# A change to a kernel

A Trainium2 kernel in raw Bass. Each change is traced through the code before it is run; then its result is given, and at the end why.

## The inputs

The reference program's inputs, by name, type and shape:

~~~text
x: float32 [4, 256, 256]
ctx_1024: float32 [4, 4096, 256]
mask_Bx1xSxS2_if1: int32 [4, 1, 256, 4096]
L0_xattn_Wv: float32 [16, 16]
L0_xattn_Wk: float32 [16, 16]
L0_xattn_Wq: float32 [16, 16]
L0_xattn_Wo: float32 [256, 256]
L0_xattn_bo: float32 [256]
L0_attn_Wq: float32 [256, 256]
L0_attn_bq: float32 [256]
L0_attn_Wk: float32 [256, 256]
L0_attn_bk: float32 [256]
L0_attn_Wv: float32 [256, 256]
L0_attn_bv: float32 [256]
L0_attn_Wo: float32 [256, 256]
L0_attn_bo: float32 [256]
L0_ffn_Wg: float32 [256, 8]
L0_ffn_We: float32 [256, 256]
L0_ffn_be: float32 [256]
L1_xattn_w_q: float32 [256, 256]
L1_xattn_w_k: float32 [256, 256]
L1_xattn_w_v: float32 [256, 256]
L1_attn_norm_w: float32 [256]
L1_attn_norm_b: float32 [256]
L1_attn_fwd_in_proj_w: float32 [512, 128]
L1_attn_fwd_conv_w: float32 [256, 1, 4]
L1_attn_fwd_conv_b: float32 [256]
L1_attn_fwd_x_proj_w: float32 [40, 256]
L1_attn_fwd_dt_proj_w: float32 [256, 8]
L1_attn_fwd_dt_proj_b: float32 [256]
L1_attn_fwd_A_log: float32 [256, 16]
L1_attn_fwd_D: float32 [256]
L1_attn_fwd_out_proj_w: float32 [128, 256]
L1_attn_bwd_in_proj_w: float32 [512, 128]
L1_attn_bwd_conv_w: float32 [256, 1, 4]
L1_attn_bwd_conv_b: float32 [256]
L1_attn_bwd_x_proj_w: float32 [40, 256]
L1_attn_bwd_dt_proj_w: float32 [256, 8]
L1_attn_bwd_dt_proj_b: float32 [256]
L1_attn_bwd_A_log: float32 [256, 16]
L1_attn_bwd_D: float32 [256]
L1_attn_bwd_out_proj_w: float32 [128, 256]
L1_ffn_tile_sigs: float32 [8, 256]
L1_ffn_W: float32 [8, 256, 256]
L1_ffn_b: float32 [8, 256]
~~~

## The kernel

This version passes the check below. Parts that the changes do not touch are left out, as marked.

~~~python
import math
from contextlib import ExitStack
import concourse.bass as bass
from concourse import mybir
ALU = mybir.AluOpType
ACT = mybir.ActivationFunctionType
AX = mybir.AxisListType
F32 = mybir.dt.float32
BF16 = mybir.dt.bfloat16
I32 = mybir.dt.int32
U32 = mybir.dt.uint32
P = 128
B, S, E, SK = 4, 256, 256, 4096
H, D = 16, 16
T = S // P
ROWS = B * T
C = E // P
KT = SK // P
HG = 4
# ... lines 20 to 24 left out
EX = 8
CAP = 4 * 256 // EX
VP = D + 1
class Chain:
    def __init__(self, eng, sem):
        self.eng, self.sem, self.n = eng, sem, 0
# ... lines 31 to 48 left out
    sb = lambda name, shape, dt=F32: ctx.enter_context(nc.sbuf_tensor(f"{stage}_{name}", shape, dt))
    def sem(name):
        sems.append(nc.alloc_semaphore(f"{stage}_{name}"))
        return sems[-1]
# ... lines 53 to 56 left out
LEAD = 3
FIRST_P = -(H + LEAD)
CROSS_PER = 4
GROUPS = H // HG
# ... lines 61 to 76 left out
SSM_P = [64, 72, 81, 90]
N_HALF = N_STATE // 2
# ... lines 79 to 84 stand in the diff
    m = CROSS_PER * (p - FIRST_P) + slot
    return m if m < CROSS_ITS else None
# ... lines 87 to 98 left out
def ctx_unit(p, slot, first=0):
# ... lines 100 to 116 left out
def attention(nc, a, X, ps, ident, tops, rows, wide, out):
    ctx, sb, sem = scope(nc, "attn")
    with ctx:
# ... lines 120 to 124 left out
        region = lambda i: arena[:, bounds[i]:bounds[i + 1]]
        kx = [region(i) for i in range(2)]
        vstage = region(2).rearrange("p (k j d) -> p k j d", k=KT, d=D)
        values = [region(3 + i).rearrange("p (k v) -> p k v", k=KT) for i in range(2)]
        probs = [region(5 + i).rearrange("p (j s) -> p j s", j=HG) for i in range(2)]
        qpad = region(7).rearrange("p (g s) -> p g s", g=GROUPS)
        mstage = [region(8 + i).bitcast(I32) for i in range(2)]
        early = sb("early", [P, 8832])
        late = sb("late", [P, 7232])
        def cut(tile, start, *shape):
            size = math.prod(shape)
            part = tile[:, start:start + size]
            if len(shape) == 2:
                return part.rearrange("p (a b) -> p a b", a=shape[0])
            if len(shape) == 3:
                return part.rearrange("p (a b c) -> p a b c", a=shape[0], b=shape[1])
            if len(shape) == 4:
                return part.rearrange("p (a b c d) -> p a b c d", a=shape[0], b=shape[1], c=shape[2])
            return part
# ... lines 144 to 179 left out
        accT = cut(early, 0, GROUPS, S)
# ... lines 181 to 184 left out
        ones = sb("ones", [P, P])
        general = sb("general", [P, B], I32)
# ... lines 187 to 200 stand in the diff
        rstd = sb("rstd", [P, T])
        mhalf = sb("mhalf", [P, T])
        wq = cut(early, 5760, C, GROUPS, HG, 32)
        wk = cut(early, 6784, C, GROUPS, HG, 32)
        wv = cut(early, 7808, C, E)
        wo = sb("wo", [P, C, E])
        bq = sb("bq", [P, GROUPS])
# ... lines 208 to 210 left out
        xn = cut(early, 2560, T, E)
        xnT = cut(early, 8320, C, S)
# ... lines 213 to 229 left out
        be = sb("be", [P, E])
# ... lines 231 to 249 left out
        wq2, wk2 = wqk2[:, 0], wqk2[:, 1]
        wv2 = sb("wv2", [P, C, E])
        G = sb("G", [P, C, E])
# ... lines 253 to 266 left out
        gm = wo0[:, 0, :].bitcast(I32)
        gkeep = wo0[:, 1, :]
        gneg = bo0
        gs = o_both[:].rearrange("p i (j s) -> p (i j) s", s=S)
        gM = wqk2[:].rearrange("p i c s -> p (i c) s")
        gacc = Mpad.rearrange("p c s -> p (c s)")
        gturn = sb("gturn", [P, T, HG, 32])
# ... lines 274 to 288 stand in the diff
        misc_made, misc_taken = sem("misc_made"), sem("misc_taken")
        checked, bad_ready = sem("checked"), sem("bad_ready")
        s_made, s_copied, picked, nmax_ready, e_ready = sem("s_made"), sem("s_copied"), sem("picked"), sem("nmax_ready"), sem("e_ready")
        sel_ready, pm_ready, pm_turned, pT_ready = sem("sel_ready"), sem("pm_ready"), sem("pm_turned"), sem("pT_ready")
# ... lines 293 to 299 stand in the diff
        ssm_loaded, a_exp, a_ready, ssm_zeroed, ssm_consts = sem("ssm_loaded"), sem("a_exp"), sem("a_ready"), sem("ssm_zeroed"), sem("ssm_consts")
        xs_ready, xs2_ready, cv_ready, u_ready, xcd_ready = sem("xs_ready"), sem("xs2_ready"), sem("cv_ready"), sem("u_ready"), sem("xcd_ready")
# ... lines 302 to 306 left out
        gen = {n: sem(f"gen_{n}") for n in ("scores", "copied", "taken", "shifted", "exp", "value_placed", "pv", "acc", "turned", "turn", "heads", "step")}
# ... lines 308 to 310 left out
        acc, S_, T_, M_ = ps[:, 4, 0:S], ps[:, 5, :], ps[:, 6, :], ps[:, 7, :]
# ... lines 312 to 318 left out
        misc = {}
        block = ctx.enter_context(nc.Block())
        @block.tensor
        def _(pe):
            def begin(*name):
                misc[name] = len(misc)
# ... lines 325 to 332 stand in the diff
                        pe.wait_ge(exp_done, last_user(unit) + 1)
                    first = unit_bank(unit)
                    for u in range(2):
                        k0 = (2 * kk + u) * P
                        for j in (2 * i, 2 * i + 1):
                            rows = slice(32 * j, 32 * j + 32)
                            mm = pe.matmul(ps[:, first + j - 2 * i, u * S:(u + 1) * S], kx[n % 2][rows, k0:k0 + P], qpad[rows, n % GROUPS, b * S:(b + 1) * S],
                                           start=True, stop=True)
                    mm.then_inc(scores_made, 1)
# ... lines 342 to 355 stand in the diff
                for t in range(T):
                    mm = pe.transpose(M_[:, t * P:(t + 1) * P], accT[:, g, t * P:(t + 1) * P], ident[:])
                mm.then_inc(misc_made, 1)
            def count_bad(b):
                pe.wait_ge(bad_ready, b + 1)
                begin("bad", b)
                pe.matmul(M_[:, 0:1], ones[:], bad[:], start=True, stop=True).then_inc(misc_made, 1)
            def general_batch(b, m):
# ... lines 364 to 380 left out
                for g in range(GROUPS):
# ... lines 382 to 387 left out
                    if g:
                        pe.wait_ge(s_["turn"], g)
# ... lines 390 to 399 left out
                pe.wait_ge(s_["turn"], GROUPS)
                pe.wait_ge(s_["heads"], GROUPS)
# ... lines 402 to 496 left out
            def make_places(b):
# ... lines 498 to 501 left out
                for t in range(T):
                    part = M_[:, t * EX:(t + 1) * EX]
# ... lines 504 to 587 left out
            def start_y(i):
# ... lines 589 to 591 left out
                pe.matmul(y_of(i), ident[:], xcp[:, :, TAPS - 1:], start=True, stop=False, skip_group_check=True).then_inc(y_started, 1)
# ... lines 593 to 627 left out
            def ffn_products(b, n):
# ... lines 629 to 632 left out
                for c in range(C):
                    mm = pe.matmul(ps[:, 5 + unit % 2, :], xmT[:, c, t * P:(t + 1) * P], w3[:, c, 2 * pair:2 * pair + 2, :].rearrange("p e n -> p (e n)"),
# ... lines 635 to 675 stand in the diff
                    m = cross_it(p, slot)
                    if m is not None:
# ... lines 678 to 680 left out
                    elif cross_it(p, slot - 1) == CROSS_ITS - 1 or (slot == 0 and cross_it(p - 1, CROSS_PER - 1) == CROSS_ITS - 1):
# ... lines 682 to 688 left out
                    unit = ctx_unit(p, slot, CTX_TURN + 1)
                    if unit is not None:
# ... lines 691 to 696 stand in the diff
                        if ending and d == 1:
                            turn_heads(h, m if m is not None else CROSS_ITS - 1)
                    if slot == 1:
                        if 0 <= p + 1 < B * H and (p + 1) % H:
                            scores(p + 1)
                        if ending and d == 0:
                            turn_acc(h, GROUPS - 1)
# ... lines 704 to 785 left out
        def _(sp):
            x = a["x"].rearrange("b (t p) d -> b p t d", p=P)
            def load_group(n):
                b, g = n // GROUPS, n % GROUPS
# ... lines 790 to 802 stand in the diff
                    sp.wait_ge(mask_checked, i - 1)
# ... lines 804 to 824 stand in the diff
                    sp.dma_start(w[:, c, :, :, 0:D].rearrange("p g j d -> p (g j) d"),
                                 a[name][c * P:(c + 1) * P, :].rearrange("p (h d) -> p h d", d=D)).then_inc(w_loaded, 16)
            for w, name in ((bv, "bv1"), (bo, "bo1")):
                sp.dma_start(w[:], a[name].partition_broadcast(P)).then_inc(w_loaded, 16)
            for w, name in ((wv, "wv1T"), (wo, "wo1T")):
                sp.dma_start(w[:], a[name].rearrange("(c p) n -> p c n", p=P)).then_inc(w_loaded, 16)
            for w, name in ((bq, "bq1"), (bk, "bk1")):
                for j in range(HG):
                    sp.dma_start(w[32 * j:32 * j + D, :], a[name][j]).then_inc(w_loaded, 16)
            for w, name in ((wq2, "wq2"), (wk2, "wk2"), (wv2, "wv2T")):
                sp.dma_start(w[:], a[name].rearrange("(c p) n -> p c n", p=P)).then_inc(ctx_w_loaded, 16)
            sp.dma_start(wg[:], a["wg"].rearrange("(c p) n -> p c n", p=P)).then_inc(moe_loaded, 16)
            sp.dma_start(we[:], a["we"].rearrange("(c p) n -> p c n", p=P)).then_inc(moe_loaded, 16)
            sp.dma_start(be[:], a["be"].partition_broadcast(P)).then_inc(moe_loaded, 16)
# ... lines 839 to 846 left out
            def load_keys(n):
# ... lines 848 to 850 left out
                for c in range(C):
                    sp.dma_start(ck[n % CHUNKS_HELD][:, c, :], a["ctxT"][b * C + c, :, m * 512:(m + 1) * 512]).then_inc(ck_loaded[n % CHUNKS_HELD], 16)
# ... lines 853 to 857 left out
            def load_states(i, half):
# ... lines 859 to 867 left out
                part = rows[i].rearrange("(w q n) s -> q n w s", w=2, q=QUADS)[q]
                for c in range(4):
                    sp.dma_start(bc[n % BC_HELD][32 * c:32 * c + 32], part[c].partition_broadcast(32)).then_inc(bc_loaded[n % BC_HELD], 16)
# ... lines 871 to 875 left out
            def load_wide(i, k):
# ... lines 877 to 884 left out
                for w, tile in ((0, dt4[k]), (1, du4[k])):
                    part = wide[i, w, k * P:(k + 1) * P].rearrange("(j c) s -> c j s", c=32)
                    for n in range(4):
                        sp.dma_start(tile[32 * n:32 * n + 32], part).then_inc(wide_loaded[k], 16)
            sp.wait_ge(scores_made, 2 * PAIRS_OF_KT * (B * GROUPS - 1))
# ... lines 890 to 904 left out
            for p in range(CTX_P[0], LAST_P):
                for slot in range(CROSS_PER):
# ... lines 907 to 927 left out
                    if slot == 0:
                        for b in batches(15, p):
                            sp.wait_ge(y_used, EX * (b + 1))
                            sp.dma_start(out[b].rearrange("(t p) d -> p t d", p=P), X[:, b * T:(b + 1) * T, :]).then_inc(stored, 16)
            sp.wait_ge(stored, 16 * B)
        @block.gpsimd
        def _(pool):
            step = Chain(pool, pool_step)
            def root(k):
# ... lines 937 to 946 stand in the diff
                step(pool.tensor_tensor(mfold[:, 0:2], mfold[:, 0:2], mfold[:, 2:4], ALU.add))
                step(pool.tensor_tensor(mfold[:, 4:5], mfold[:, 0:1], mfold[:, 1:2], ALU.add))
# ... lines 949 to 951 left out
                pool.tensor_scalar(bad[:], mfold[:, 6:7], -1.0, 1.0, ALU.mult, ALU.add).then_inc(bad_ready, 1)
            def general_batch(b):
# ... lines 954 to 957 left out
                def load_keys(g, k, it):
                    pool.wait_ge(s_["copied"], it)
                    k0 = bass.ds(k * P, P)
                    for j in range(HG):
                        r = g % 2 * 64 + j * D
                        pool.dma_start(gK[32 * j:32 * j + D, :], a["ctxT"][b * C + g // 2, r:r + D, k0]).then_inc(s_["key_loaded"], 16)
# ... lines 964 to 966 left out
                def masked(it, steps):
                    n = it * 8 + steps
                    pool.tensor_scalar(gneg[:], gm[:], 0.0, None, ALU.is_equal).then_inc(s_["step"], 1)
                    pool.wait_ge(s_["step"], n + 1)
                    pool.sem_inc(passed, 1)
                    pool.tensor_scalar(gkeep[:], gneg[:], -1.0, 1.0, ALU.mult, ALU.add).then_inc(s_["step"], 1)
                    pool.wait_ge(s_["step"], n + 2)
                    pool.sem_inc(passed, 1)
                    pool.tensor_scalar(gneg[:], gneg[:], NEG, None, ALU.mult).then_inc(s_["step"], 1)
                    pool.wait_ge(s_["step"], n + 3)
                    pool.wait_ge(s_["copied"], it + 1)
                    pool.tensor_tensor(gs[:], gs[:], keep4, ALU.mult).then_inc(s_["step"], 1)
                    pool.wait_ge(s_["step"], n + 4)
                    pool.tensor_tensor(gs[:], gs[:], neg4, ALU.add).then_inc(s_["step"], 1)
                    pool.wait_ge(s_["step"], n + 5)
                    pool.sem_inc(passed, 1)
                for g in range(GROUPS):
                    first = 2 * g * KT
                    extra = 5 * g
                    def largest(k, it):
# ... lines 987 to 991 left out
                        pool.wait_ge(s_["top_stored"], (k + (g * KT + 1)) * 16)
                        pool.sem_inc(s_["step"], 2)
# ... lines 994 to 998 left out
                    for i in range(P // KT):
                        pool.dma_start(flat(gM)[i * KT:(i + 1) * KT, :], tops).then_inc(s_["top_loaded"], 16)
                    pool.wait_ge(s_["top_loaded"], (g + 1) * (P // KT) * 16)
                    pool.partition_all_reduce(flat(gM), flat(gM), P, bass.bass_isa.ReduceOp.max).then_inc(s_["step"], 1)
                    pool.wait_ge(s_["step"], (first + KT) * 8 + extra + 1)
                    def shifted(k, it, nth):
# ... lines 1005 to 1010 left out
                        pool.tensor_copy(gv[:, 0:HG * VP].rearrange("p (j v) -> p j v", v=VP)[:, :, 0:D], gV[:]).then_inc(s_["value_placed"], 1)
                        masked(it, extra + 1)
                        pool.tensor_tensor(gs[:], gs[:], gM[:], ALU.subtract).then_inc(s_["shifted"], 1)
                        pool.sem_inc(s_["step"], 3)
# ... lines 1015 to 1018 left out
                    pool.wait_ge(s_["turn"], g + 1)
                    n = (first + 2 * KT) * 8 + extra + 1
                    pool.tensor_tensor(gone[:], gturn[:, :, :, D], gone_m[:], ALU.pow).then_inc(s_["step"], 1)
                    pool.wait_ge(s_["step"], n + 1)
                    pool.sem_inc(passed, 1)
                    pool.tensor_tensor(heads[:, :, g * HG * D:(g + 1) * HG * D].rearrange("p t (j d) -> p t j d", d=D), gturn[:, :, :, 0:D],
                                       gone[:].unsqueeze(3).to_broadcast([P, T, HG, D]), ALU.mult).then_inc(s_["heads"], 1)
                    pool.sem_inc(s_["step"], 3)
# ... lines 1027 to 1031 left out
            def keep_top(p):
# ... lines 1033 to 1035 left out
                    pool.wait_ge(pm_turned, p)
                pool.tensor_scalar(pm[:], work[:, i], LOW, None, ALU.is_equal).then_inc(sel_ready, 1)
# ... lines 1038 to 1062 stand in the diff
            pool.memset(upto[:], 1.0).then_inc(pool_step, 1)
            step.n += 1
            pool.wait_ge(pool_step, step.n)
# ... lines 1066 to 1080 stand in the diff
                    find_bad(h)
                if ending and d == 1:
# ... lines 1083 to 1089 left out
                if ending and d == 2:
# ... lines 1091 to 1093 left out
                    pool.tensor_tensor(X[:, h * T:(h + 1) * T], X[:, h * T:(h + 1) * T], bo[:].unsqueeze(1).to_broadcast([P, T, E]), ALU.add).then_inc(bo_added, 1)
# ... lines 1095 to 1121 left out
                for b in batches(-6, p):
# ... lines 1123 to 1128 left out
                    pool.tensor_tensor(xs, xs, nb.unsqueeze(1).to_broadcast([P, T, E]), ALU.add).then_inc(xs2_ready, 1)
                if p == SSM_P[0] - 4:
                    pool.wait_ge(misc_taken, misc["qk", B - 1, GROUPS - 1] + 1)
# ... lines 1132 to 1136 left out
        def _(act):
            def cross_exp(m):
                if m >= 2:
                    act.wait_ge(pv_done, m - 1)
                for i in range(2):
                    act.wait_ge(scores_made, 2 * m + i + 1)
                    first = unit_bank(2 * m + i)
                    act.activation(probs[m % 2][:, 2 * i:2 * i + 2], ps[:, first:first + 2, :], ACT.Exp, scale=1.0 / 16.0).then_inc(exp_done, 1)
            def copy_acc(n):
# ... lines 1146 to 1149 left out
                act.copy(accT[:, g, :], acc).then_inc(acc_copied, 1)
            def take_misc(out, part, *name):
                act.wait_ge(misc_made, misc[name] + 1)
                act.copy(out, part).then_inc(misc_taken, 1)
# ... lines 1154 to 1157 left out
            def take_scores(p):
# ... lines 1159 to 1161 left out
                act.copy(s[:, p % 2].rearrange("p t k -> p (t k)"), S_).then_inc(s_copied, 1)
# ... lines 1163 to 1182 left out
            def general_batch(b):
                s_ = {**gen, **gen_dma[b]}
                def copy(it):
                    act.wait_ge(s_["scores"], it + 1)
                    act.copy(gs[:], slots[:, :, 0:S]).then_inc(s_["copied"], 1)
# ... lines 1188 to 1190 left out
                for g in range(GROUPS):
# ... lines 1192 to 1194 left out
                    with act.Fori(0 if g else 1, KT) as k:
                        act.wait_ge(s_["taken"], k + g * KT)
                        copy(k + first)
                    act.wait_ge(s_["taken"], (g + 1) * KT)
# ... lines 1199 to 1201 left out
                    with act.Fori(0 if g else 1, KT) as k:
                        act.wait_ge(s_["pv"], k + g * KT)
                        copy(k + (first + KT))
                        exp(k + g * KT)
                    act.wait_ge(s_["pv"], (g + 1) * KT)
                    act.copy(gacc[:], M_[:, 0:S]).then_inc(s_["acc"], 1)
# ... lines 1208 to 1210 left out
                    act.copy(gturn[:].rearrange("p t j v -> p (t j v)"), M_[:, 0:S]).then_inc(s_["turn"], 1)
                act.sem_inc(gen_left[b], 1)
                act.wait_ge(gen_cleared[b], 1)
            def ctx_copy(b, t, m):
# ... lines 1215 to 1218 left out
                act.copy(sc[:, t, m * 512:(m + 1) * 512], c_bank(n)).then_inc(c_copied, 1)
            def ctx_exp(b, m):
                if m == 0:
                    act.wait_ge(c_nmax, b + 1)
                for t in range(T):
                    part = sc[:, t, m * 1024:(m + 1) * 1024]
                    act.activation(part, part, ACT.Exp, scale=1.0 / 16.0, bias=cmax[:, t:t + 1], accum_out=cden[:, t, m:m + 1]).then_inc(c_exp, 1)
            def ctx_pT(b, t, w):
# ... lines 1227 to 1230 left out
                act.copy(cpT[:, n % 2], c_bank(n)).then_inc(c_pT, 1)
# ... lines 1232 to 1241 left out
            def take_xd(i):
# ... lines 1243 to 1246 left out
                act.copy(xd[0:40, d, :], M_[0:40, 0:S]).then_inc(misc_taken, 1)
# ... lines 1248 to 1273 left out
            def gates(b):
                act.wait_ge(lmax_ready, b + 1)
# ... lines 1276 to 1290 stand in the diff
                ending = 0 <= h < B and p + LEAD >= 0
                for slot in range(CROSS_PER):
# ... lines 1293 to 1390 left out
        def _(dve):
            count = [0]
# ... lines 1393 to 1396 left out
            def normalise(k, x, out):
                for t in range(T):
                    step(dve.bn_stats(stats[:, t], x[:, t]))
                    step(dve.bn_aggr(mv[:, t], stats[:, t]))
                dve.tensor_scalar(ve[:], mv[:, :, 1], EPS, None, ALU.add).then_inc(var_ready, 1)
                dve.wait_ge(rstd_ready, k + 1)
                step(dve.tensor_scalar(out[:, 0], x[:, 0], mv[:, 0, 0:1], rstd[:, 0:1], ALU.subtract, ALU.mult))
                return dve.tensor_scalar(out[:, 1], x[:, 1], mv[:, 1, 0:1], rstd[:, 1:2], ALU.subtract, ALU.mult)
# ... lines 1405 to 1420 left out
            def add(b, name):
# ... lines 1422 to 1462 left out
            def ctx_max(b, t, m):
                dve.wait_ge(c_copied, b * CTX_UNITS + 2 * T * m + t + 3)
                dve.reduce_max(mx[:, t, m:m + 1], sc[:, t, m * 1024:(m + 1) * 1024], AX.X).then_inc(c_max, 1)
# ... lines 1466 to 1476 left out
            def ssm_norms(b):
# ... lines 1478 to 1480 left out
                dve.tensor_tensor(x, x, xs, ALU.add).then_inc(dve_step, 1)
                count[0] += 1
                normalise(norms[0], xs, xs).then_inc(xs_ready, 1)
# ... lines 1484 to 1496 left out
            def add_log(i):
                dve.wait_ge(l_ready, i + 1)
                dve.scalar_tensor_tensor(out=dt, in0=cvv, scalar=0.0, in1=dt, op0=ALU.max, op1=ALU.add).then_inc(dt_ready, 1)
# ... lines 1500 to 1503 left out
            def half_states(i, half):
# ... lines 1505 to 1521 left out
                dve.tensor_tensor_scan(flat(states), flat(decay[n % 2]), flat(states), 0.0, ALU.mult, ALU.add).then_inc(scanned, 1)
                dve.wait_ge(scanned, n + 1)
                dve.tensor_tensor(states, states, slot_c.unsqueeze(1).to_broadcast([P, 4, S]), ALU.mult).then_inc(hc_ready, 1)
            def gate_pass(i):
# ... lines 1526 to 1528 left out
                part = gx[:, d] if d == 0 else gx[:, d, :, ::-1]
                dve.tensor_tensor(part, y_of(i).rearrange("p (c s) -> p c s", c=C), sz[i % 3], ALU.mult).then_inc(gated, 1)
# ... lines 1531 to 1542 left out
            def ffn_start(b):
                x = X[:, b * T:(b + 1) * T].rearrange("p t e -> p (t e)")
                dve.wait_ge(misc_made, misc["fb", b] + 1)
                dve.tensor_tensor(yb.rearrange("p t e -> p (t e)"), x, M_, ALU.add).then_inc(misc_taken, 1)
                dve.wait_ge(misc_taken, misc["fb", b] + 1)
            def ffn_add(b, n):
# ... lines 1549 to 1551 left out
                step(dve.scalar_tensor_tensor(out=y, in0=y_pair(unit)[:, 0], scalar=foh[:, t, 2 * pair:2 * pair + 1], in1=y, op0=ALU.mult, op1=ALU.add))
                out_y = X[:, b * T + t] if pair == EX // 2 - 1 else y
                dve.scalar_tensor_tensor(out=out_y, in0=y_pair(unit)[:, 1], scalar=foh[:, t, 2 * pair + 1:2 * pair + 2], in1=y, op0=ALU.mult, op1=ALU.add).then_inc(y_used, 1)
                dve.wait_ge(y_used, unit + 1)
# ... lines 1556 to 1561 stand in the diff
                    n = (p - 1 - FIRST_P) // CROSS_PER - 1
                    if (p - 1 - FIRST_P) % CROSS_PER == 0 and 0 <= n < B * GROUPS and n % GROUPS < GROUPS - 1:
                        divide(n // GROUPS, n % GROUPS)
# ... lines 1565 to 1568 left out
                    for b in due_after("out", p):
                        dve.wait_ge(bo_added, b + 1)
                        add(b, "out")
                        normalise(norms[0], X[:, b * T:(b + 1) * T], xm).then_inc(xm_ready, 1)
# ... lines 1573 to 1577 left out
                    for b in due_after("place", p):
                        add_expert(b)
                        normalise(norms[0], X[:, b * T:(b + 1) * T], xc).then_inc(xc_ready, 1)
# ... lines 1581 to 1620 left out
                if turn == 6:
                    for b in batches(9, p):
                        add(b, "sout")
                        normalise(norms[0], X[:, b * T:(b + 1) * T], xm).then_inc(fx_ready, 1)
                        norms[0] += 1
                if turn == 5 and ending and d == 0:
                    divide(h, GROUPS - 1)
# ... lines 1628 to 1635 stand in the diff
            def select(p):
                i = p % 2
# ... lines 1638 to 1643 left out
                for turn in range(TOPK // 8):
                    between(p, turn)
                    n = base + 4 * turn
                    for t in range(T):
                        if turn:
                            dve.wait_ge(picked, n - T + t + 1)
                        dve.max(top[:, t, turn], s[:, i, t] if turn == 0 else work[:, i, t]).then_inc(picked, 1)
# ... lines 1651 to 1666 stand in the diff
                else:
                    for turn in range(TOPK // 8):
                        between(p, turn)
def program(nc, a, out, tops, rows, wide):
    with ExitStack() as ctx:
        X = ctx.enter_context(nc.sbuf_tensor("X", [P, ROWS, E], F32))
        ident = ctx.enter_context(nc.sbuf_tensor("ident", [P, P], F32))
        ps = ctx.enter_context(nc.psum_tensor("ps", [P, 8, 512], F32))
        attention(nc, a, X, ps, ident, tops, rows, wide, out)
# ... lines 1676 to 1681 stand in the diff
    ctx = np.asarray(i["ctx_1024"])
    return {
        "x": c(i["x"]),
# ... lines 1685 to 1691 stand in the diff
        "bq1": c(np.asarray(i["L0_attn_bq"]).reshape(H // HG, HG, D).transpose(1, 2, 0)),
        "bk1": c(np.asarray(i["L0_attn_bk"]).reshape(H // HG, HG, D).transpose(1, 2, 0)),
        "wg": c(i["L0_ffn_Wg"]), "we": c(i["L0_ffn_We"]), "be": c(i["L0_ffn_be"]), "ctx": c(ctx),
        "wq2": c(i["L1_xattn_w_q"]), "wk2": c(i["L1_xattn_w_k"]), "wv2T": c(np.asarray(i["L1_xattn_w_v"]).T),
        "nw": c(i["L1_attn_norm_w"]), "nb": c(i["L1_attn_norm_b"]),
        "win": c(np.stack([w.T for w in both(i, "in_proj_w")], 1)),
# ... lines 1698 to 1708 left out
def kernel(**inputs):
# ... lines 1710 to 1716 left out
    rows = nc.dram_tensor("rows", (2 * B, 2 * N_STATE, S), F32, kind="Internal").ap()
    wide = nc.dram_tensor("wide", (2 * B, 2, C * P, S), F32, kind="Internal").ap()
# ... lines 1719 to 1721 left out
~~~

## The check

Each version is built for the chip and then run in the instruction-level simulator with its race detector on. The run must end, and the outputs must be finite and agree with the reference within bounds. A version can fail by a data race, a semaphore race, a deadlock, NaN or inf, wrong values, a read of memory that it has not written, or a refusal by the build. The simulator fills memory that was never written with NaN and refuses most reads of bytes that still belong to an earlier tile.

## Change 1, to the kernel above

~~~diff
--- before.py
+++ after.py
@@ -79,6 +79,7 @@
 QUADS = N_STATE // 4
 BC_HELD = 4
 MASK_PIECE = 1024
+FIRST_KT = 8
 MASK_PIECES = B * S * SK // (P * MASK_PIECE) // B
 SMALLEST, LARGEST = 1.0e-12, 1.0e12
 def cross_it(p, slot):
@@ -187,14 +188,11 @@
         heads = cut(early, 1024, T, E)
         headsT = cut(early, 1536, C, S)
         W2 = cut(early, 2048, C, E)
-        w16 = sb("w16", [D, 2, D])
-        m16 = sb("m16", [D, D])
+        wqd, wkd = cut(early, 5248, P), cut(early, 5376, 2, P)
         Mpad = cut(early, 4864, 2, P)
         Vbd = cut(early, 5120, P)
         wo0 = cut(early, 4096, C, E)
         bo0 = cut(early, 4608, E)
-        xn_all = region(5).rearrange("p (r e) -> p r e", r=ROWS)
-        xnT_all = region(6).rearrange("p (c s) -> p c s", c=C)
         stats = sb("stats", [P, T, 6])
         mv = sb("mv", [P, T, 2])
         ve = sb("ve", [P, T])
@@ -274,15 +272,16 @@
         gone = sb("gone", [P, T, HG])
         gone_m = sb("gone_m", [P, T, HG])
         x_loaded = [sem(f"x_loaded{b}") for b in range(B)]
-        fold_loaded, wo_loaded, zeroed, v_placed = sem("fold_loaded"), sem("wo_loaded"), sem("zeroed"), sem("v_placed")
-        fold_made, fold_copied, m_placed = sem("fold_made"), sem("fold_copied"), sem("m_placed")
+        fold_loaded, wo_loaded, v_placed = sem("fold_loaded"), sem("wo_loaded"), sem("v_placed")
+        fold_made, fold_copied = sem("fold_made"), sem("fold_copied")
         kx_zeroed = sem("kx_zeroed")
         consts, ident_ready, w_zeroed, w_loaded = sem("consts"), sem("ident_ready"), sem("w_zeroed"), sem("w_loaded")
         var_ready, rstd_ready, xn_ready = sem("var_ready"), sem("rstd_ready"), sem("xn_ready")
-        xall_ready, xall_turned, xall_copied = sem("xall_ready"), sem("xall_turned"), sem("xall_copied")
-        q_made, q_copied, bo0_added, bo_added = sem("q_made"), sem("q_copied"), sem("bo0_added"), sem("bo_added")
+        x0_ready, x0_turned, x0_copied = sem("x0_ready"), sem("x0_turned"), sem("x0_copied")
+        q_made, q_first, q_copied, bo0_added, bo_added = sem("q_made"), sem("q_first"), sem("q_copied"), sem("bo0_added"), sem("bo_added")
         dve_step, pool_step, passed = sem("dve_step"), sem("pool_step"), sem("passed_pool")
         k_loaded = [sem(f"k_loaded{i}") for i in range(2)]
+        k_first, v_first = [sem(f"k_first{i}") for i in range(2)], [sem(f"v_first{i}") for i in range(2)]
         v_loaded, values_ready = sem("v_loaded"), sem("values_ready")
         mask_loaded, mask_checked = [sem(f"mask_loaded{i}") for i in range(2)], sem("mask_checked")
         scores_made, exp_done, pv_done, acc_copied = sem("scores_made"), sem("exp_done"), sem("pv_done"), sem("acc_copied")
@@ -293,7 +292,7 @@
         ao_ready = sem("ao_ready")
         moe_loaded, moe_consts, lmax_ready, den_ready = sem("moe_loaded"), sem("moe_consts"), sem("lmax_ready"), sem("den_ready")
         oh_ready, ohsum_ready, xm_ready, xc_ready = sem("oh_ready"), sem("ohsum_ready"), sem("xm_ready"), sem("xc_ready")
-        ctx_w_loaded, g_copied = sem("ctx_w_loaded"), sem("g_copied")
+        ctx_w_loaded = sem("ctx_w_loaded")
         ck_loaded, cv_loaded = [sem(f"ck_loaded{i}") for i in range(CHUNKS_HELD)], [sem(f"cv_loaded{i}") for i in range(CHUNKS_HELD)]
         c_scores, c_copied, c_max, c_nmax, c_exp = sem("c_scores"), sem("c_copied"), sem("c_max"), sem("c_nmax"), sem("c_exp")
         c_turned, c_pT, c_pv, o_ready = sem("c_turned"), sem("c_pT"), sem("c_pv"), sem("o_ready")
@@ -325,8 +324,14 @@
                 pe.wait_ge(misc_taken, misc[name])
             def cross_scores(m):
                 b, n, kk = m // 64, m // PAIRS_OF_KT, m % PAIRS_OF_KT
-                if kk == 0:
-                    pe.wait_ge(k_loaded[n % 2], 64 * (n // 2 + 1))
+                if n == 0 and kk in (0, FIRST_KT // 2):
+                    pe.wait_ge(k_first[1 if kk else 0], 64)
+                elif kk == 0:
+                    pe.wait_ge(k_loaded[n % 2], 64 * ((n + 1) // 2))
+                if m == 0:
+                    pe.wait_ge(q_first, 1)
+                if m == 1:
+                    pe.wait_ge(q_copied, GROUPS - 1)
                 for i in range(2):
                     unit = 2 * m + i
                     if last_user(unit) >= 0:
@@ -342,14 +347,43 @@
             def cross_products(m):
                 n, kk = m // PAIRS_OF_KT, m % PAIRS_OF_KT
                 if kk == 0:
-                    pe.wait_ge(values_ready, n + 1)
+                    pe.wait_ge(values_ready, n + 2 if n else 1)
                     pe.wait_ge(acc_copied, n)
+                if n == 0 and kk == FIRST_KT // 2:
+                    pe.wait_ge(values_ready, 2)
                 pe.wait_ge(exp_done, 2 * m + 2)
                 for u in range(2):
                     for j in range(HG):
                         mm = pe.matmul(acc[32 * j:32 * j + 32], values[n % 2][:, 2 * kk + u, j * VP:j * VP + 32], probs[m % 2][:, j, u * S:(u + 1) * S],
                                        start=(kk == 0 and u == 0), stop=(kk == PAIRS_OF_KT - 1 and u == 1), skip_group_check=True)
                 mm.then_inc(pv_done, 1)
+            def turn_x0(b):
+                pe.wait_ge(x0_ready, b + 1)
+                begin("x0", b)
+                for c in range(C):
+                    for t in range(T):
+                        mm = pe.transpose(M_[:, c * S + t * P:c * S + (t + 1) * P], xn[:, t, c * P:(c + 1) * P], ident[:])
+                mm.then_inc(misc_made, 1)
+            def make_q0(b, c):
+                pe.wait_ge(misc_taken, misc["x0", b] + 1)
+                begin("q0", b, c)
+                for i in range(2):
+                    mm = pe.matmul(M_[:, i * S:(i + 1) * S], Mpad[:, i, :], xnT[:, c, :], start=True, stop=True)
+                mm.then_inc(misc_made, 1)
+            def fold_output():
+                pe.wait_ge(wo_loaded, 32)
+                pe.wait_ge(v_placed, 16)
+                begin("W2")
+                for c in range(C):
+                    mm = pe.matmul(M_[:, c * E:(c + 1) * E], Vbd[:], wo0[:, c, :], start=True, stop=True)
+                mm.then_inc(misc_made, 1)
+            def fold_context():
+                pe.wait_ge(ctx_w_loaded, 48)
+                begin("G")
+                for i in range(C):
+                    for c in range(C):
+                        mm = pe.matmul(M_[:, i * E:(i + 1) * E], wq2[:, c, i * P:(i + 1) * P], wk2[:, c, :], start=(c == 0), stop=(c == C - 1))
+                mm.then_inc(misc_made, 1)
             def turn_acc(b, g):
                 pe.wait_ge(acc_copied, GROUPS * b + g + 1)
                 begin("acc", b, g)
@@ -635,41 +669,17 @@
                                    start=(c == 0), stop=(c == C - 1))
                 mm.then_inc(y_made, 1)
             pe.wait_ge(fold_loaded, 32)
-            pe.matmul(ps[0:D, 6, 0:D], w16[:, 0, :], w16[:, 1, :], start=True, stop=True).then_inc(fold_made, 1)
+            pe.matmul(ps[:, 5, 0:2 * P], wqd, wkd.rearrange("p c s -> p (c s)"), start=True, stop=True).then_inc(fold_made, 1)
             pe.wait_ge(ident_ready, 1)
-            for b in range(B):
-                pe.wait_ge(xall_ready, b + 1)
-                if b >= 2:
-                    pe.wait_ge(xall_copied, b - 1)
-                for c in range(C):
-                    for t in range(T):
-                        mm = pe.transpose(ps[:, b % 2, c * S + t * P:c * S + (t + 1) * P], xn_all[:, b * T + t, c * P:(c + 1) * P], ident[:])
-                mm.then_inc(xall_turned, 1)
-            pe.wait_ge(m_placed, 16 * 8)
-            for w in range(2):
-                pe.wait_ge(xall_copied, 2 * w + 2)
-                for g in range(GROUPS):
-                    i = w * GROUPS + g
-                    if w:
-                        pe.wait_ge(q_copied, i - 3)
-                    pe.matmul(ps[:, 2 + g, :], Mpad[:, g % 2, :], xnT_all[:, g // 2, w * 512:(w + 1) * 512], start=True, stop=True).then_inc(q_made, 1)
-            pe.wait_ge(wo_loaded, 32)
-            pe.wait_ge(v_placed, 16 * 8)
+            pe.wait_ge(x0_ready, 1)
             for c in range(C):
-                mm = pe.matmul(ps[:, 7, c * E:(c + 1) * E], Vbd[:], wo0[:, c, :], start=True, stop=True)
-            mm.then_inc(fold_made, 1)
-            pe.wait_ge(q_copied, 8)
-            pe.wait_ge(fold_copied, 2)
-            pe.wait_ge(ctx_w_loaded, 48)
-            for i in range(C):
-                for c in range(C):
-                    mm = pe.matmul(ps[:, 7, i * E:(i + 1) * E], wq2[:, c, i * P:(i + 1) * P], wk2[:, c, :], start=(c == 0), stop=(c == C - 1))
-            mm.then_inc(fold_made, 1)
-            pe.wait_ge(g_copied, 1)
-            pe.wait_ge(moe_loaded, 48)
-            pe.wait_ge(moe_consts, 2)
-            pe.wait_ge(consts, 5)
-            pe.wait_ge(w_loaded, 16 * 16)
+                for t in range(T):
+                    mm = pe.transpose(ps[:, 7, c * S + t * P:c * S + (t + 1) * P], xn[:, t, c * P:(c + 1) * P], ident[:])
+            mm.then_inc(x0_turned, 1)
+            pe.wait_ge(fold_copied, 1)
+            pe.wait_ge(x0_copied, 1)
+            for g in range(GROUPS):
+                pe.matmul(ps[:, 4 + g, 0:S], Mpad[:, g % 2, :], xnT[:, g // 2, :], start=True, stop=True).then_inc(q_made, 1)
             for p in range(FIRST_P, LAST_P):
                 done = p - 1
                 for slot in range(CROSS_PER):
@@ -691,6 +701,21 @@
                         ctx_products(*unit)
                     h, d = (p + LEAD) // H, (p + LEAD) % H
                     ending = 0 <= h < B and p + LEAD >= 0
+                    b = p - FIRST_P
+                    if 0 < b < B:
+                        if slot == 0:
+                            turn_x0(b)
+                        if slot in (1, 2):
+                            make_q0(b, slot - 1)
+                        if slot == 3 and b == 1:
+                            fold_output()
+                        if slot == 3 and b == 2:
+                            fold_context()
+                    if b == B and slot == 0:
+                        pe.wait_ge(moe_loaded, 48)
+                        pe.wait_ge(moe_consts, 2)
+                        pe.wait_ge(consts, 5)
+                        pe.wait_ge(w_loaded, 16 * 16)
                     if slot == 0:
                         if 0 <= done < B * H:
                             turn_pm(done)
@@ -790,13 +815,18 @@
                 if n >= 2:
                     sp.wait_ge(scores_made, 2 * PAIRS_OF_KT * (n - 1))
                 else:
-                    sp.wait_ge(kx_zeroed, n + 1)
+                    sp.wait_ge(kx_zeroed, 3)
                 for j in range(HG):
                     r = g % 2 * 64 + j * D
                     sp.dma_start(kx[n % 2][32 * j:32 * j + D, :], a["ctxT"][b * C + g // 2, r:r + D, :]).then_inc(k_loaded[n % 2], 16)
-                if n:
-                    sp.wait_ge(values_ready, n)
+                sp.wait_ge(values_ready, n + 1)
                 sp.dma_start(region(2), a["ctxV"][n]).then_inc(v_loaded, 16)
+            def load_first(part, keys):
+                sp.wait_ge(kx_zeroed, part + 1)
+                for j in range(HG):
+                    sp.dma_start(kx[0][32 * j:32 * j + D, keys], a["ctxT"][0, j * D:(j + 1) * D, keys]).then_inc(k_first[part], 16)
+                cols = slice(keys.start // P * HG * D, keys.stop // P * HG * D)
+                sp.dma_start(region(2)[:, cols], a["ctxV"][0][:, cols]).then_inc(v_first[part], 16)
             def load_mask(i):
                 b, piece = i // MASK_PIECES, i % MASK_PIECES
                 if i >= 2:
@@ -804,21 +834,15 @@
                 part = a["maskT"][b].rearrange("k q -> (k q)").rearrange("(p n) -> p n", p=P)
                 sp.dma_start(mstage[i % 2], part[:, piece * MASK_PIECE:(piece + 1) * MASK_PIECE]).then_inc(mask_loaded[i % 2], 16)
             sp.dma_start(X[:, 0:T, :], x[0]).then_inc(x_loaded[0], 16)
-            sp.dma_start(w16[:, 0, :], a["wq0"]).then_inc(fold_loaded, 16)
-            sp.dma_start(w16[:, 1, :], a["wk0"]).then_inc(fold_loaded, 16)
+            sp.dma_start(wqd, a["wq0d"]).then_inc(fold_loaded, 16)
+            sp.dma_start(wkd, a["wk0d"]).then_inc(fold_loaded, 16)
+            load_first(0, slice(0, FIRST_KT * P))
+            load_first(1, slice(FIRST_KT * P, SK))
             for b in range(1, B):
                 sp.dma_start(X[:, b * T:(b + 1) * T, :], x[b]).then_inc(x_loaded[b], 16)
-            load_group(0)
             sp.dma_start(wo0[:], a["wo0T"].rearrange("(c p) n -> p c n", p=P)).then_inc(wo_loaded, 16)
             sp.dma_start(bo0[:], a["bo0"].partition_broadcast(P)).then_inc(wo_loaded, 16)
-            sp.wait_ge(fold_copied, 1)
-            sp.wait_ge(zeroed, 2)
-            for gc in range(2):
-                for j in range(HG):
-                    r = 64 * gc + D * j
-                    sp.dma_start(Mpad[r:r + D, gc, 32 * j:32 * j + D], m16[:]).then_inc(m_placed, 16)
-            for h in range(P // D):
-                sp.dma_start(Vbd[h * D:(h + 1) * D, h * D:(h + 1) * D], a["wv0"]).then_inc(v_placed, 16)
+            sp.dma_start(Vbd[:], a["wv0d"]).then_inc(v_placed, 16)
             sp.wait_ge(w_zeroed, 4)
             for w, name in ((wq, "wq1T"), (wk, "wk1T")):
                 for c in range(C):
@@ -937,10 +961,20 @@
                 pool.wait_ge(var_ready, k + 1)
                 pool.tensor_tensor(rstd[:], ve[:], mhalf[:], ALU.pow).then_inc(rstd_ready, 1)
             def place_values(n):
-                pool.wait_ge(v_loaded, 16 * (n + 1))
+                pool.wait_ge(v_loaded, 16 * n)
                 if n >= 2:
                     pool.wait_ge(pv_done, PAIRS_OF_KT * (n - 1))
                 pool.tensor_copy(values[n % 2][:, :, 0:HG * VP].rearrange("p k (j v) -> p k j v", v=VP)[:, :, :, 0:D], vstage).then_inc(values_ready, 1)
+            def place_first(part, tiles):
+                pool.wait_ge(v_first[part], 16)
+                pool.tensor_copy(values[0][:, tiles, 0:HG * VP].rearrange("p k (j v) -> p k j v", v=VP)[:, :, :, 0:D], vstage[:, tiles]).then_inc(values_ready, 1)
+            def add_bias0(b):
+                pool.wait_ge(wo_loaded, 32)
+                pool.wait_ge(x0_ready, b + 1)
+                pool.tensor_tensor(X[:, b * T:(b + 1) * T], X[:, b * T:(b + 1) * T], bo0[:].unsqueeze(1).to_broadcast([P, T, E]), ALU.add).then_inc(bo0_added, 1)
+            def place_ones(i):
+                pool.memset(values[i][:, :, 0:HG * VP].rearrange("p k (j v) -> p k j v", v=VP)[:, :, :, D:VP], 1.0).then_inc(pool_step, 1)
+                pool.memset(values[i][:, :, HG * VP:], 1.0).then_inc(consts, 1)
             def find_bad(b):
                 pool.wait_ge(mask_checked, MASK_PIECES * (b + 1))
                 step(pool.tensor_tensor(mfold[:, 0:4], mzero[:, b, 0:4], mzero[:, b, 4:8], ALU.add))
@@ -1038,25 +1072,23 @@
                 pool.wait_ge(sel_ready, p + 1)
                 pool.wait_ge(e_ready, T * (p + 1))
                 pool.tensor_tensor(pm[:], pm[:], e[:, i], ALU.mult).then_inc(pm_ready, 1)
-            pool.memset(kx[0], 0.0).then_inc(kx_zeroed, 1)
+            pool.memset(kx[0][:, 0:FIRST_KT * P], 0.0).then_inc(kx_zeroed, 1)
+            pool.memset(mhalf[:], -0.5).then_inc(pool_step, 1)
             pool.memset(ident[:], 0.0).then_inc(pool_step, 1)
-            pool.wait_ge(pool_step, 1)
+            pool.wait_ge(pool_step, 2)
             pool.affine_select(out=ident[:], in_=ident[:], compare_op=ALU.not_equal, fill=1.0, base=0,
                                pattern=[[-1, P]], channel_multiplier=1).then_inc(ident_ready, 1)
-            pool.memset(mhalf[:], -0.5).then_inc(pool_step, 1)
-            pool.memset(Mpad[:], 0.0).then_inc(zeroed, 1)
-            pool.memset(Vbd[:], 0.0).then_inc(zeroed, 1)
-            pool.wait_ge(pool_step, 2)
-            step.n = 2
+            pool.memset(kx[0][:, FIRST_KT * P:], 0.0).then_inc(kx_zeroed, 1)
+            root(0)
+            pool.wait_ge(x0_ready, 1)
+            place_ones(0)
+            place_first(0, slice(0, FIRST_KT))
+            place_first(1, slice(FIRST_KT, KT))
+            place_ones(1)
+            step.n = 4
             pool.memset(kx[1], 0.0).then_inc(kx_zeroed, 1)
-            root(0)
             for w in (wq, wk, bq, bk):
                 pool.memset(w[:], 0.0).then_inc(w_zeroed, 1)
-            root(1)
-            root(2)
-            root(3)
-            for i in range(2):
-                pool.memset(values[i], 1.0).then_inc(consts, 1)
             pool.memset(ones[:], 1.0).then_inc(consts, 1)
             pool.memset(gv[:], 1.0).then_inc(consts, 1)
             pool.memset(gone_m[:], -1.0).then_inc(consts, 1)
@@ -1066,15 +1098,14 @@
             pool.affine_select(out=upto[:], in_=upto[:], compare_op=ALU.is_ge, fill=0.0, base=0,
                                pattern=[[1, P]], channel_multiplier=-1).then_inc(moe_consts, 1)
             pool.iota(expert[:], pattern=[[1, EX]], base=0, channel_multiplier=0, allow_small_or_imprecise_dtypes=True).then_inc(moe_consts, 1)
-            pool.wait_ge(consts, 5)
-            place_values(0)
-            pool.wait_ge(wo_loaded, 32)
-            pool.wait_ge(xall_ready, B)
-            pool.tensor_tensor(X[:], X[:], bo0[:].unsqueeze(1).to_broadcast([P, ROWS, E]), ALU.add).then_inc(bo0_added, 1)
             roots = [B]
             for p in range(FIRST_P, LAST_P):
                 h, d = (p + LEAD) // H, (p + LEAD) % H
                 ending = 0 <= h < B and p + LEAD >= 0
+                if p - FIRST_P < B:
+                    add_bias0(p - FIRST_P)
+                    if p - FIRST_P + 1 < B:
+                        root(p - FIRST_P + 1)
                 if 0 <= p - 1 < B * H:
                     keep_top(p - 1)
                 if ending and d == 0:
@@ -1276,15 +1307,12 @@
                 for t in range(T):
                     act.activation(ex[:, t], lg[:, t], ACT.Exp, bias=lmax[:, t:t + 1], accum_out=den[:, t:t + 1]).then_inc(den_ready, 1)
             flat_c = lambda tile: tile.rearrange("p c s -> p (c s)")
-            for b in range(B):
-                act.wait_ge(xall_turned, b + 1)
-                act.copy(xnT_all[:, :, b * S:(b + 1) * S], ps[:, b % 2, :].rearrange("p (c s) -> p c s", c=C)).then_inc(xall_copied, 1)
-            for w in range(2):
-                for g in range(GROUPS):
-                    act.wait_ge(q_made, w * GROUPS + g + 1)
-                    act.copy(qpad[:, g, w * 512:(w + 1) * 512], ps[:, 2 + g, :]).then_inc(q_copied, 1)
-            act.wait_ge(fold_made, 3)
-            act.copy(G[:].rearrange("p c n -> p (c n)"), ps[:, 7, :]).then_inc(g_copied, 1)
+            act.wait_ge(fold_made, 1)
+            act.copy(Mpad[:].rearrange("p c s -> p (c s)"), ps[:, 5, 0:2 * P]).then_inc(fold_copied, 1)
+            act.wait_ge(x0_turned, 1)
+            act.copy(flat_c(xnT), ps[:, 7, :]).then_inc(x0_copied, 1)
+            act.wait_ge(q_made, 1)
+            act.copy(qpad[:, 0, 0:S], ps[:, 4, 0:S]).then_inc(q_first, 1)
             for p in range(FIRST_P, LAST_P):
                 done = p - 1
                 h, d = (p + LEAD) // H, (p + LEAD) % H
@@ -1556,6 +1584,19 @@
             def between(p, turn):
                 h, d = (p + LEAD) // H, (p + LEAD) % H
                 ending = 0 <= h < B and p + LEAD >= 0
+                b = p - FIRST_P
+                if 0 < b < B and turn == 0:
+                    take_dve(xnT[:].rearrange("p c s -> p (c s)"), M_, "x0", b)
+                if turn == 4 and b + 1 < B:
+                    normalise_x0(b + 1)
+                if 0 < b < B:
+                    if turn in (1, 3):
+                        c = turn // 2
+                        take_dve(qpad[:, 2 * c:2 * c + 2, b * S:(b + 1) * S], M_.rearrange("p (g s) -> p g s", g=2), "q0", b, c)
+                    if turn == 5 and b == 1:
+                        take_dve(W2[:].rearrange("p c n -> p (c n)"), M_, "W2")
+                    if turn == 5 and b == 2:
+                        take_dve(G[:].rearrange("p c n -> p (c n)"), M_, "G")
                 if turn == 1:
                     for i in passes(5, p):
                         gate_pass(i)
@@ -1628,8 +1669,7 @@
                     dve.wait_ge(misc_taken, misc["acc", h, GROUPS - 1] + 1)
                     check(h)
                 if turn == 0 and ending and d == 2:
-                    if h == 0:
-                        dve.wait_ge(bo0_added, 1)
+                    dve.wait_ge(bo0_added, h + 1)
                     add(h, "projected")
                     normalise(norms[0], X[:, h * T:(h + 1) * T], xn).then_inc(xn_ready, 1)
                     norms[0] += 1
@@ -1651,16 +1691,20 @@
                     for t in range(T):
                         dve.wait_ge(picked, n + t + 1)
                         dve.match_replace(work[:, i, t], top[:, t, turn], s[:, i, t] if turn == 0 else work[:, i, t], LOW).then_inc(picked, 1)
+            norms = [0]
+            def normalise_x0(b):
+                dve.wait_ge(x_loaded[b], 16)
+                normalise(norms[0], X[:, b * T:(b + 1) * T], xn).then_inc(x0_ready, 1)
+                norms[0] += 1
+            def take_dve(out, part, *name):
+                dve.wait_ge(misc_made, misc[name] + 1)
+                dve.tensor_copy(out, part).then_inc(misc_taken, 1)
+            normalise_x0(0)
+            for g in range(1, GROUPS):
+                dve.wait_ge(q_made, g + 1)
+                dve.tensor_copy(qpad[:, g, 0:S], ps[:, 4 + g, 0:S]).then_inc(q_copied, 1)
             dve.memset(v[:], 1.0).then_inc(dve_step, 1)
-            count[0] = 1
-            dve.wait_ge(fold_made, 1)
-            dve.tensor_copy(m16[:], ps[0:D, 6, 0:D]).then_inc(fold_copied, 1)
-            for b in range(B):
-                dve.wait_ge(x_loaded[b], 16)
-                normalise(b, X[:, b * T:(b + 1) * T], xn_all[:, b * T:(b + 1) * T]).then_inc(xall_ready, 1)
-            norms = [B]
-            dve.wait_ge(fold_made, 2)
-            dve.tensor_copy(W2[:], ps[:, 7, :].rearrange("p (c n) -> p c n", c=C)).then_inc(fold_copied, 1)
+            count[0] += 1
             for p in range(FIRST_P, LAST_P):
                 if 0 <= p < B * H:
                     select(p)
@@ -1676,6 +1720,12 @@
 def both(i, name):
     import numpy as np
     return [np.asarray(i[f"L1_attn_{d}_{name}"]) for d in ("fwd", "bwd")]
+def spaced(w, step):
+    import numpy as np
+    laid = np.zeros((P, P // D * step), np.float32)
+    for h in range(P // D):
+        laid[h * D:(h + 1) * D, h * step:h * step + D] = np.asarray(w)
+    return laid
 def layouts(i):
     import numpy as np
     c = lambda v: np.ascontiguousarray(v)
@@ -1685,7 +1735,7 @@
         "maskT": c(np.asarray(i["mask_Bx1xSxS2_if1"]).reshape(B, S, SK).transpose(0, 2, 1)),
         "ctxT": c(ctx.transpose(0, 2, 1).reshape(B * C, P, SK)),
         "ctxV": c(ctx.reshape(B, KT, P, H // HG, HG * D).transpose(0, 3, 2, 1, 4).reshape(B * H // HG, P, KT * HG * D)),
-        "wq0": c(i["L0_xattn_Wq"]), "wk0": c(i["L0_xattn_Wk"]), "wv0": c(i["L0_xattn_Wv"]),
+        "wq0d": spaced(i["L0_xattn_Wq"], D), "wk0d": spaced(i["L0_xattn_Wk"], 2 * D).reshape(P, 2, P), "wv0d": spaced(i["L0_xattn_Wv"], D),
         "wo0T": c(np.asarray(i["L0_xattn_Wo"]).T), "bo0": c(i["L0_xattn_bo"]),
         "wq1T": c(np.asarray(i["L0_attn_Wq"]).T), "wk1T": c(np.asarray(i["L0_attn_Wk"]).T),
         "wv1T": c(np.asarray(i["L0_attn_Wv"]).T), "wo1T": c(np.asarray(i["L0_attn_Wo"]).T),
~~~

### Trace

**Step 1. Hunks in order.**
- `FIRST_KT = 8`: first part of group 0's keys, 1024 of 4096.
- `w16`, `m16`, `xn_all`, `xnT_all` go. `wqd` is `early` 5248..5376 and `wkd` 5376..5632.
- Semaphores: `zeroed`, `m_placed`, `xall_*` and `g_copied` go. `x0_*`, `q_first`, `k_first[2]` and `v_first[2]` come.
- PE: `cross_scores`/`cross_products` waits; new `turn_x0`, `make_q0`, `fold_output`, `fold_context` on M_ (bank 7); shorter prologue on banks 4 to 7.
- SP: `load_group` counts, `load_first`, whole block-diagonal weights.
- Pool: `place_first`, `place_ones`, `add_bias0`, a new opening, roots in the loop.
- ACT copies `Mpad`, `xnT` and `qpad` group 0. DVE takes the rest in `between`; `bo0_added` becomes per batch.
- Host: `spaced`, `wq0d`, `wk0d`, `wv0d`.

**Step 2. Is the folded matrix the old one?** `spaced(Wq, 16)` puts Wq at rows 16h, columns 16h; `spaced(Wk, 32)` puts Wk at rows 16h, columns 32h. A matmul is `lhsT.T @ rhs`, so rows 16h, columns 32h hold Wq.T @ Wk. For h = 4·gc + j that is row 64·gc + 16j, column 128·gc + 32j, exactly the old `Mpad[r:r + D, gc, 32 * j:32 * j + D]`. All else is zero, as the old memset gave. `wv0d` gives the old `Vbd` blocks. Values agree.

**Step 3. Placement in `early`.** bo0 4608..4864, Mpad 4864..5120, Vbd 5120..5248, wqd to 5376, wkd to 5632, wq from 5760. xn is 2560..3072 and xnT 8320..8832, the tile's end. Printed cuts are disjoint among those live here. Cuts in left-out lines cannot be tested.

**Step 4. Prologue PSUM.** The fold writes bank 5, the x0 transposes bank 7. The q matmuls write banks 4, 5, 6, 7 after `pe.wait_ge(fold_copied, 1)` and `pe.wait_ge(x0_copied, 1)`, so ACT's reads of 5 and 7 are over. ACT then reads bank 4 and DVE 5, 6, 7, each after its own `q_made` count. Could `acc` (bank 4) be overwritten early? `cross_scores(0)` waits `q_first` 1, ahead of the first product. Could `turn_x0(1)` overwrite bank 7 under DVE? `m == 1` waits `q_copied` 3, and p = FIRST_P covers m = 0..3, before that turn. No bank conflict here.

**Step 5. Key and value counts.** `load_first` gives four key DMAs per part, 64 on each `k_first`; kk 0 and kk 4 wait on them, and kk = 4 starts at tile 8, key 1024. For n = 1 the wait is 64·(2//2) = 64, for n = 2 it is 64 on `k_loaded[0]`, whose first load is group 2, for n = 3 it is 128. `values_ready`: parts give 1 and 2, then `place_values(n)` gives n + 2, matching `n + 2 if n else 1`. `load_group(n)` waits n + 1, so group 1 overwrites `vstage` only after both parts, and group 15 waits 16, set by `place_values(14)`. `v_loaded` 16·n counts from group 1. The zeroing of `kx` is covered by `part + 1` and 3.

**Step 6. Are the ones in `values[0]` there when PE reads them?** `values[n % 2][:, 2 * kk + u, j * VP:j * VP + 32]` reaches column 82. `place_ones(0)` writes the column D of each head and all from 68 on; `place_first` writes 0:D, so there is no overlap needing order. PE waits only `values_ready`, not `consts`. Each Q7 core runs its queue in order, and the Trainium skill's GPSIMD page says an instruction completes when all eight cores are done with their writes. So completion of `place_first(0)` implies that every core finished both memsets. For `values[1]`, Pool itself waits `pool_step` 5 before the loop, ahead of `place_values(1)`. This is the thinnest order in the change: a detector that did not carry earlier same-engine instructions would object, but PE's own loops signal only on their last matmul, which relies on the same kind of order.

**Step 7. Pool counts.** `pool_step`: mhalf and ident give 2, waited before `affine_select` and root(0); two `place_ones` give 4, upto 5, with `step.n` 4 then 5. `consts`: two from `place_ones`, then ones, gv, gone_m, total 5, the PE wait. The removed Pool wait on `consts` also covered gv and gone_m for the general path; Pool reaches that only after results of PE, which waited `consts` 5 at b == B.

**Step 8. The interleaved batches.** PE at FIRST_P+1: x0(1), q0(1,0), q0(1,1), W2; at +2: x0, q0, q0, G; at +3: x0, q0, q0. DVE takes x0 at turn 0, q0 at 1 and 3, W2 or G at 5: the same sequence, so `misc` indices match. `normalise_x0(b+1)` at turn 4 overwrites xn after x0(b) was taken, and for b = 0 after the `q_made` waits. xnT is overwritten only after PE's later transposes, which follow the q matmuls in program order. The PSUM page states that matmuls start and complete in that order.

**Step 9. Who now orders G and W2 for PE?** `g_copied` and `fold_copied` 2 are gone. The next `begin`, x0(2) after W2 and x0(3) after G, waits `misc_taken` past them. The batch-3 q copies precede m = 192 (p = 29), and `turn_acc` begins from p = -3. All ordered.

**Step 10. Cycle?** x0(2) on PE needs DVE turn 4 at FIRST_P+1, which needs Pool root(2), behind `add_bias0(1)`, needing `x0_ready` 2 and `wo_loaded` 32. SP issues wo0 and bo0 before `w_zeroed`. root(3) sits at Pool's FIRST_P+2; a `place_values(2)` issued earlier would wait `pv_done` 16 and block, but where the loop calls it is left out, so nothing printed closes a cycle. DVE `norms` 0..3 match roots 0..3, and `roots = [B]` continues.

**Step 11. Bias.** `add_bias0(b)` writes X only after `x0_ready` b+1; batch h's projection waits `bo0_added` h + 1. bo0 is reused as `gneg` only in the general path, on Pool, after all four.

**Step 12. Forecast.** No printed line shows a fault. The riskiest access is PE's read of the ones in `values[0]`, closed by `pe.wait_ge(values_ready, n + 2 if n else 1)` with Pool's per-core order. The left-out Pool schedule and other `early` cuts remain. A pass is expected.

Verdict before the run: it passes the check (chance of passing: 76 in 100).

### Result

The version passed the check. It also gave the right result on a Trainium2 chip.

## Why change 1 passed

A near version failed with a semaphore race:

~~~text
SemaphoreRace: DVE (I-18446) increments semaphore 121:attn_q_copied from 1 to 2 and is not ordered after PE (I-68)'s wait for it >= 1, which can be met by Activation (I-14400) (incremented it to 1) and also by this update: on hardware the wait may pass after either.
~~~

From that version to this one:

~~~diff
--- before.py
+++ after.py
@@ -279,5 +279,5 @@
         var_ready, rstd_ready, xn_ready = sem("var_ready"), sem("rstd_ready"), sem("xn_ready")
         x0_ready, x0_turned, x0_copied = sem("x0_ready"), sem("x0_turned"), sem("x0_copied")
-        q_made, q_copied, bo0_added, bo_added = sem("q_made"), sem("q_copied"), sem("bo0_added"), sem("bo_added")
+        q_made, q_first, q_copied, bo0_added, bo_added = sem("q_made"), sem("q_first"), sem("q_copied"), sem("bo0_added"), sem("bo_added")
         dve_step, pool_step, passed = sem("dve_step"), sem("pool_step"), sem("passed_pool")
         k_loaded = [sem(f"k_loaded{i}") for i in range(2)]
@@ -330,7 +330,7 @@
                     pe.wait_ge(k_loaded[n % 2], 64 * ((n + 1) // 2))
                 if m == 0:
-                    pe.wait_ge(q_copied, 1)
+                    pe.wait_ge(q_first, 1)
                 if m == 1:
-                    pe.wait_ge(q_copied, GROUPS)
+                    pe.wait_ge(q_copied, GROUPS - 1)
                 for i in range(2):
                     unit = 2 * m + i
@@ -1313,5 +1313,5 @@
             act.copy(flat_c(xnT), ps[:, 7, :]).then_inc(x0_copied, 1)
             act.wait_ge(q_made, 1)
-            act.copy(qpad[:, 0, 0:S], ps[:, 4, 0:S]).then_inc(q_copied, 1)
+            act.copy(qpad[:, 0, 0:S], ps[:, 4, 0:S]).then_inc(q_first, 1)
             for p in range(FIRST_P, LAST_P):
                 done = p - 1
~~~

The easiest break was PE's first read of `qpad`. Two engines fill batch 0's part of it: ACT copies group 0 from bank 4 after `act.wait_ge(q_made, 1)`, and DVE copies groups 1 to 3 after `q_made` 2, 3 and 4. Nothing orders ACT's copy against DVE's.

In the near version all four copies increment `q_copied`, and PE waits `pe.wait_ge(q_copied, 1)` before m = 0, which uses group 0. The message names that wait (PE I-68), ACT's increment to 1 (I-14400) and DVE's increment from 1 to 2 (I-18446). On hardware a DVE increment could arrive first and pass the wait while ACT's copy is unfinished, so PE could read group 0 unwritten. That outcome on a chip is not run.

The rule comes from the message: a wait that one engine's increment is meant to meet must not also be satisfiable by another engine's increment that is ordered neither after the wait nor after the increments that the wait counts.

The passing version gives ACT's copy its own `q_first`, with `pe.wait_ge(q_first, 1)` at m = 0. `q_copied` is then incremented by DVE alone, and `pe.wait_ge(q_copied, GROUPS - 1)` at m = 1 needs all three of its copies.

The trace in hindsight. Step 4 decided it: it counts `q_first` 1 and `q_copied` 3 correctly. It uses them for banks 4 and 7, and does not ask which engine's increment could meet each wait, the risk the near version shows.

Step 9 is unsupported, and probably false, in "`turn_acc` begins from p = -3": the call printed there turns only `GROUPS - 1` of batch 0. `divide` for batch 0, group 0 already falls at p = -14, so an earlier turn is likely, though its call is left out. Both come after FIRST_P + 3 = -16, so the conclusion stands.

Step 1's "DVE takes the rest in `between`" is too broad: DVE's copies of `qpad` groups 1 to 3 for batch 0 stand before the loop.

Step 3's other `early` cuts and step 10's `place_values` calls rested on left-out lines. The passes settle those for the check, and the right chip result supports them. Step 6's detector doubt is settled: no objection was raised.

To carry over. When a change splits copies that one wait guards between two engines, check that each threshold can be met only by the intended increments; a partial count on a semaphore shared by unordered engines does not say whose copy finished.
